# Reordering of the preparation jobs, an earlier third split piece, and constant-one fills moved to other places and engines

A Trainium2 kernel in raw Bass, reviewed for correctness before it was run.

## The reference

~~~python
import numpy as np
import jax
import jax.numpy as jnp
def _softmax(x, axis=-1):
    return jax.nn.softmax(x, axis=axis)
def _gelu(x):
    return jax.nn.gelu(x, approximate=True)
def _silu(x):
    return jax.nn.silu(x)
def _sigmoid(x):
    return jax.nn.sigmoid(x)
def _layernorm(x, axis=-1, eps=1e-05):
    m = jnp.mean(x, axis=axis, keepdims=True)
    v = jnp.var(x, axis=axis, keepdims=True)
    return (x - m) / jnp.sqrt(v + eps)
def _scatter_add(tgt, idx, src, axis=0):
    return tgt.at[idx].add(src)
def _segment_sum(src, seg, n):
    return jax.ops.segment_sum(src, seg, n)
kernel_name = 'mk_cond_resid_d1_seqx_r4_c2baba'
def setup_inputs(seed: int=0):
    np.random.seed(seed)
    _w = jnp.asarray
    def _rec_inputs():
        import jax
        import jax.numpy as jnp
        _rk = jax.random.key(seed)
        x = 7.22e-05 + 1 * jax.random.normal(jax.random.fold_in(_rk, 1), (2, 1024, 256), jnp.float32)
        _lenS = 1024 - jax.random.randint(jax.random.fold_in(_rk, 7), (2,), 0, max(1, 1024 // 4) + 1, jnp.int32)
        _lenS2 = 1024 - jax.random.randint(jax.random.fold_in(_rk, 8), (2,), 0, max(1, 1024 // 4) + 1, jnp.int32)
        cond_2048 = 0.997298 + 0.498944 * jax.random.normal(jax.random.fold_in(_rk, 11), (2, 512), jnp.float32)
        return (x, cond_2048)
    x, cond_2048 = _rec_inputs()
    def _L0_cond_setup():
        import jax, jax.numpy as jnp
        import numpy as np
        EPS_IN = 1e-05
        EPS_DM = 1e-08
        def _dcoef(weight, style):
            return jax.lax.rsqrt(jnp.einsum('oi,bi->bo', jnp.square(weight), jnp.square(style)) + EPS_DM)
        key = jax.random.key(seed)
        ks = jax.random.split(key, 7)
        B, S, H = (8, 256, 256)
        lim = 1.0 / np.sqrt(H)
        u = lambda k, shp: jax.random.uniform(k, shp, jnp.float32, -lim, lim)
        return {'x': jax.random.normal(ks[0], (B, S, H), jnp.float32), 'q_weight': u(ks[1], (H, H)), 'k_weight': u(ks[2], (H, H)), 'v_weight': u(ks[3], (H, H)), 'w_weight': u(ks[4], (H, H)), 'u_weight': u(ks[5], (H, H)), 'styles': jax.random.normal(ks[6], (B, 2 * H), jnp.float32) * 0.5 + 1.0, 'num_heads': 16}
    _L0_cond_all = _L0_cond_setup()
    _L0_cond_in = {k: v for k, v in _L0_cond_all.items() if k in ('q_weight', 'k_weight', 'v_weight', 'w_weight', 'u_weight')}
    del _L0_cond_all
    return {'x': x, 'cond_2048': cond_2048, 'L0_cond_q_weight': _L0_cond_in['q_weight'], 'L0_cond_k_weight': _L0_cond_in['k_weight'], 'L0_cond_v_weight': _L0_cond_in['v_weight'], 'L0_cond_w_weight': _L0_cond_in['w_weight'], 'L0_cond_u_weight': _L0_cond_in['u_weight']}
def reference(x, cond_2048, L0_cond_q_weight, L0_cond_k_weight, L0_cond_v_weight, L0_cond_w_weight, L0_cond_u_weight):
    import jax
    import jax.numpy as jnp
    def _L0_cond_ref(x, q_weight, k_weight, v_weight, w_weight, u_weight, styles, num_heads):
        import jax, jax.numpy as jnp
        import numpy as np
        EPS_IN = 1e-05
        EPS_DM = 1e-08
        def _dcoef(weight, style):
            return jax.lax.rsqrt(jnp.einsum('oi,bi->bo', jnp.square(weight), jnp.square(style)) + EPS_DM)
        B, S, H = x.shape
        nh = num_heads
        d = H // nh
        scale = jnp.asarray(d, x.dtype) ** (-0.5)
        s1 = styles[:, :H]
        s2 = styles[:, H:]
        x = x * s1[:, None, :]
        mu = jnp.mean(x, axis=-1, keepdims=True)
        var = jnp.mean(jnp.square(x - mu), axis=-1, keepdims=True)
        x = (x - mu) * jax.lax.rsqrt(var + EPS_IN)
        q_dc = _dcoef(q_weight, s1)
        k_dc = _dcoef(k_weight, s1)
        v_dc = _dcoef(v_weight, s1)
        w_dc = _dcoef(w_weight, s2)
        u_dc = _dcoef(u_weight, s2)
        def heads(t):
            return t.reshape(B, S, nh, d).transpose(0, 2, 1, 3)
        q = heads(jnp.einsum('bsh,oh->bso', x, q_weight) * q_dc[:, None, :])
        k = heads(jnp.einsum('bsh,oh->bso', x, k_weight) * k_dc[:, None, :])
        v_flat = jnp.einsum('bsh,oh->bso', x, v_weight) * v_dc[:, None, :] * s2[:, None, :]
        skip = v_flat
        v = heads(v_flat)
        attn = jnp.einsum('bhqd,bhkd->bhqk', q, k) * scale
        attn = jax.nn.softmax(attn, axis=-1)
        out = jnp.einsum('bhqk,bhkd->bhqd', attn, v).transpose(0, 2, 1, 3).reshape(B, S, H)
        out = jnp.einsum('bsh,oh->bso', out, w_weight) * w_dc[:, None, :]
        skip = jnp.einsum('bsh,oh->bso', skip, u_weight) * u_dc[:, None, :]
        return out + skip
    x = x + _L0_cond_ref(x, L0_cond_q_weight, L0_cond_k_weight, L0_cond_v_weight, L0_cond_w_weight, L0_cond_u_weight, cond_2048, 16)
    return x
_drawn_inputs = setup_inputs
def setup_inputs(seed=0):
    import zlib
    import numpy as np
    out = dict(_drawn_inputs(seed))
    spreads = {}
    factors = {}
    for name, (base, spread) in spreads.items():
        noise = np.random.default_rng([zlib.crc32(name.encode()), seed]).standard_normal(out[name].shape)
        drawn = base * np.exp(spread * noise) if base else spread * noise
        out[name] = jnp.asarray(drawn.astype(out[name].dtype))
    for name, factor in factors.items():
        out[name] = (out[name] * factor).astype(out[name].dtype)
    return out
~~~

## The kernel before

This version passed the check below.

~~~python
from contextlib import ExitStack
import concourse.bass as bass
from concourse import mybir
F32 = mybir.dt.float32
BF16 = mybir.dt.bfloat16
ALU = mybir.AluOpType
ACT = mybir.ActivationFunctionType
AX = mybir.AxisListType
P = 128
NH = 16
Q, K, V, W, U = range(5)
Q_PIECES = (0, 0, 0, 1, 2, 1)
K_PIECES = (2, 1, 0, 0, 0, 1)
def cond_attention(nc: bass.Bass, x, cond, wq, wk, wv, ww, wu, out):
    B, S, H = x.shape
    D = H // NH
    HH = H // P
    TB = S // P
    NT = B * TB
    G = B * HH
    HG = NH // HH
    PG = HG // 2
    PAIRS = G * PG
    HEADS = 2 * PAIRS
    C = S // 512
    KR = len(Q_PIECES) * D
    ROWS = KR + 3
    VW = 2 * D
    STEPS = TB
    CH = TB * C
    TURN_BEFORE = 7
    EARLY = 3
    RUN = 16 * 3
    SCALE = float(D) ** -0.5
    x_v = x.rearrange("b (t p) h -> p (b t) h", p=P)
    out_v = out.rearrange("b (t p) h -> p (b t) h", p=P)
    w_in = (wq, wk, wv, ww, wu)
    piece_dram = [nc.dram_tensor(n, (G, KR // D, HG * D, S), BF16, kind="Internal").ap()
                  for n in ("q_pieces", "k_pieces")]
    den_dram = nc.dram_tensor("denominators", (HEADS, S), F32, kind="Internal").ap()
    rec_dram = nc.dram_tensor("reciprocals", (HEADS, S), F32, kind="Internal").ap()
    with ExitStack() as ctx:
        def sb(name, shape, dt):
            return ctx.enter_context(nc.sbuf_tensor(name, shape, dt))
        def sem(name):
            return ctx.enter_context(nc.semaphore(name))
        ps = ctx.enter_context(nc.psum_tensor("ps", [P, 8, 512], F32))
        MAX_BANKS, ST_BANK, PV_BANK = 3, 3, 7
        JOB_BANKS = 5
        X = sb("X", [P, NT, H], F32)
        xs = sb("xs", [P, NT, H], F32)
        xT = sb("xT", [P, HH, B * S], F32)
        Vall = sb("Vall", [P, G, TB, P], F32)
        prob = sb("prob", [P, 4, 2, S], F32)
        qst = sb("qst", [P, 4, 2, S], BF16)
        kst = sb("kst", [P, 4, 2, S], BF16)
        vbuf = sb("vbuf", [P, PG, TB, 2, VW], F32)
        ob = sb("ob", [P, 2, 512], F32)
        Wr = sb("Wr", [P, 5, HH, H], F32)
        Wsc = sb("Wsc", [P, 2, HH, H], F32)
        WT = sb("WT", [P, 3, HH, H], F32)
        WUT = sb("WUT", [P, 2, B, HH, H], F32)
        Mb = sb("Mb", [P, B, HH, H], F32)
        shared = sb("shared", [P, 7 * S], F32)
        AT = shared[:, 0:G * S].rearrange("p (g t) -> p g t", g=G)
        RD = shared[:, G * S:(G + 3) * S].rearrange("p (g t) -> p g t", g=3)
        full = shared[:, 0:2 * S].rearrange("p (i t) -> p i t", i=2)
        rest = shared[:, 2 * S:4 * S].rearrange("p (i t) -> p i t", i=2)
        pieces = shared[:, 4 * S:7 * S].bitcast(BF16).rearrange("p (i c t) -> p i c t", i=2, c=3)
        wsty = prob[:].rearrange("p s h t -> p (s h t)")[:, 0:5 * B * HH * H].rearrange("p (i a h) -> p i a h", i=5 * B, a=HH)
        cb = sb("cb", [P, B, 2, H], F32)
        s2col = sb("s2col", [P, B, HH], F32)
        dsum = sb("dsum", [P, 5, B, HH], F32)
        dcoef = sb("dcoef", [P, 5, B, HH], F32)
        vs2 = sb("vs2", [P, B, HH], F32)
        stats = sb("stats", [P, NT, 6], F32)
        mv = sb("mv", [P, NT, 2], F32)
        vareps = sb("vareps", [P, NT], F32)
        rstd = sb("rstd", [P, NT], F32)
        minus_half = sb("minus_half", [P, 5 * G], F32)
        identf = sb("identf", [P, P], F32)
        identb = sb("identb", [P, P], BF16)
        mx = sb("mx", [P, 2, TB, C], F32)
        nm = sb("nm", [P, 2, TB], F32)
        nmr = sb("nmr", [P, 2, 2, TB], F32)
        mpc = sb("mpc", [P, 2, 3, TB], BF16)
        mT = sb("mT", [3 * TB, 4, P], BF16)
        denf = xs[:, 4, 0:S * (HEADS - 4) // P]
        denl = xs[:, 5, 0:S * 2 // P]
        rlast = xs[:, 6:8].rearrange("p a h -> p (a h)")
        yb = xs[:, 0:4]
        warm = sb("warm", [P, 1], F32)
        zeros = sb("zeros", [P, TB], F32)
        x_loaded = [sem(f"x_loaded{i}") for i in range(2 * B)]
        w_loaded = [sem(f"w_loaded{w}") for w in range(5)]
        cond_loaded = [sem(f"cond_loaded{b}") for b in range(B)]
        s2_loaded = sem("s2_loaded")
        ident_ready, consts_ready, pool_own = sem("ident_ready"), sem("consts_ready"), sem("pool_own")
        styled, squared = sem("styled"), sem("squared")
        dcoef_ready, vs2_ready = sem("dcoef_ready"), sem("vs2_ready")
        dve_own, var_ready, rstd_ready, xhat_ready = sem("dve_own"), sem("var_ready"), sem("rstd_ready"), sem("xhat_ready")
        w_scaled = sem("w_scaled")
        job_done, job_emptied = sem("job_done"), sem("job_emptied")
        split_rest, split_last = sem("split_rest"), sem("split_last")
        first_stored = sem("first_stored")
        stored = [sem(f"stored{i}") for i in range(2)]
        stack_loaded = [sem(f"stack_loaded{i}") for i in range(4)]
        chunk_done, max_done, negmax_ready = sem("chunk_done"), sem("max_done"), sem("negmax_ready")
        negmax_split, msplit_own = sem("negmax_split"), sem("msplit_own")
        turned, mrow_copied = sem("turned"), sem("mrow_copied")
        mrow_loaded = [sem(f"mrow_loaded{i}") for i in range(4)]
        st_done, exp_done, pv_done = sem("st_done"), sem("exp_done"), sem("pv_done")
        v_ready, pv_free = sem("v_ready"), sem("pv_free")
        ob_moved = [sem(f"ob_moved{i}") for i in range(2)]
        ones_ready = sem("ones_ready")
        den_loaded, rec_ready, rec_stored, rd_loaded, at_ready = (
            sem("den_loaded"), sem("rec_ready"), sem("rec_stored"), sem("rd_loaded"), sem("at_ready"))
        rd_last, split_second, dcoef_own = sem("rd_last"), sem("split_second"), sem("dcoef_own")
        y_done, y_added = sem("y_done"), sem("y_added")
        y_stored = [sem(f"y_stored{i}") for i in range(4)]
        jobs = [("wt", w) for w in (Q, K, V)]
        jobs += [("xt", t) for t in range(TB // 2)]
        jobs += [("qk", 0, m, c) for m in (Q, K) for c in range(C)]
        jobs += [("v", t) for t in range(TB // 2)]
        jobs += [("xt", t) for t in range(TB // 2, TB)]
        jobs += [("v", TB // 2)] + [("qk", 1, m, c) for m in (Q, K) for c in range(C)]
        jobs += [("wu", 0, 0), ("qk", 2, Q, 0), ("wu", 1, 0), ("qk", 2, Q, 1), ("wu", 0, 1), ("v", TB // 2 + 1)]
        jobs += [("qk", 2, K, 0), ("wu", 1, 1), ("qk", 2, K, 1), ("m", 0), ("v", TB // 2 + 2)]
        jobs += [("qk", 3, m, c) for m in (Q, K) for c in range(C)] + [("v", TB - 1), ("m", 1)]
        FIRST_CHUNK = jobs.index(("qk", 1, Q, 0))
        AFTER = {"qk": 3, "v": 3, "m": 3, "wu": 1}
        REST_LAG, SECOND_LAG, THIRD_LAG = 2, 3, 4
        def chunks_after(n):
            if not FIRST_CHUNK <= n < len(jobs):
                return []
            total = EARLY * CH + 4
            at, upto = (min(total, sum(AFTER.get(j[0], 0) for j in jobs[FIRST_CHUNK:k])) for k in (n, n + 1))
            return [divmod(i, CH) for i in range(at, total if n == len(jobs) - 1 else upto)]
        def product_of(n):
            if 0 <= n < len(jobs) and jobs[n][0] == "qk" and jobs[n][1] and jobs[n][3] == C - 1:
                return qk_index(jobs[n][1], jobs[n][2])
            return None
        def job_bank(n):
            return PV_BANK - (len(jobs) - 1 - n) % JOB_BANKS
        def emptied(eng, n):
            eng.wait_ge(job_emptied, n + 1)
        def qk_index(g, m):
            return 2 * g + m
        LAST_BANKS = (3, 4, 5, 6, 7, 0, 1, 2)
        block = ctx.enter_context(nc.Block())
        @block.sync
        def _(sp):
            halves = range(0, TB, TB // 2)
            sp.dma_start(cb[:, 0], cond[0].rearrange("(s h) -> s h", s=2).partition_broadcast(P)).then_inc(cond_loaded[0], 16)
            for k, t in enumerate(halves):
                sp.dma_start(X[:, t:t + TB // 2], x_v[:, t:t + TB // 2]).then_inc(x_loaded[k], 16)
            sp.dma_start(cb[:, 1], cond[1].rearrange("(s h) -> s h", s=2).partition_broadcast(P)).then_inc(cond_loaded[1], 16)
            sp.dma_start(Wr[:, V], w_in[V].rearrange("(a p) h -> p a h", p=P)).then_inc(w_loaded[V], 16)
            for k, t in enumerate(halves):
                sp.dma_start(X[:, TB + t:TB + t + TB // 2], x_v[:, TB + t:TB + t + TB // 2]).then_inc(x_loaded[2 + k], 16)
            for w in (W, U):
                sp.dma_start(Wr[:, w], w_in[w].rearrange("(a p) h -> p a h", p=P)).then_inc(w_loaded[w], 16)
            for b in range(B):
                with nc.allow_non_contiguous_dma(reason="one style for each partition"):
                    sp.dma_start(s2col[:, b], cond[b, H:2 * H].rearrange("(a p) -> p a", p=P)).then_inc(s2_loaded, 16)
            def store_pieces(g, m, rows, done):
                i = qk_index(g, m)
                for c in range(3):
                    if c == 0:
                        emptied(sp, jobs.index(("qk", g, m, C - 1)))
                    elif c == 1:
                        sp.wait_ge(split_second, i + 1)
                    else:
                        sp.wait_ge(split_last, i + 1)
                    runs = [r for r, k in enumerate((Q_PIECES, K_PIECES)[m]) if k == c]
                    step = runs[1] - runs[0] if len(runs) > 1 else 1
                    dst = piece_dram[m][g, runs[0]:runs[-1] + 1:step, rows].rearrange("r p t -> p r t")
                    src = pieces[rows, i % 2, c:c + 1]
                    sp.dma_start(dst, src.to_broadcast([src.shape[0], len(runs), S])).then_inc(done, 16)
            def load_stacks(g, j):
                for m, stack in ((Q, qst), (K, kst)):
                    for hd in range(2):
                        row = (2 * j + hd) * D
                        sp.dma_start(stack[0:KR, j, hd], piece_dram[m][g, :, row:row + D]).then_inc(stack_loaded[j], 16)
            def move_mrow(h, hg):
                sp.wait_ge(mrow_copied, h + 1)
                sp.dma_start(qst[KR:ROWS, hg // 2, hg % 2].rearrange("c (a t) -> c a t", a=TB),
                             mT[:, hg % 4]).then_inc(mrow_loaded[hg // 2], 16)
            def move_output(g, j):
                sp.wait_ge(pv_free, g * PG + j + 2)
                for hd in range(2):
                    for c in range(C):
                        row = 32 * (2 * hd + c)
                        sp.dma_start(AT[(2 * j + hd) * D:(2 * j + hd + 1) * D, g, c * 512:(c + 1) * 512],
                                     ob[row:row + D, j % 2]).then_inc(ob_moved[j % 2], 16)
                sp.dma_start(den_dram[bass.ds(g * HG + 2 * j, 2)].rearrange("h (c t) -> (h c) t", c=C),
                             ob[D:P:32, j % 2]).then_inc(ob_moved[j % 2], 16)
            first, others = slice(0, 2 * D), slice(2 * D, P)
            for m in (Q, K):
                store_pieces(0, m, first, first_stored)
            sp.wait_ge(first_stored, 2 * RUN)
            load_stacks(0, 0)
            for m in (Q, K):
                store_pieces(0, m, others, stored[m])
            for i in range(2):
                sp.wait_ge(stored[i], RUN)
            load_stacks(0, 1)
            load_stacks(0, 2)
            for g in range(1, G):
                for m in (Q, K):
                    if (g, m) == (2, K):
                        move_mrow(0, 0)
                    if (g, m) == (3, Q):
                        move_mrow(1, 1)
                    store_pieces(g, m, slice(0, P), stored[m])
            for i in range(2):
                sp.wait_ge(stored[i], RUN * G)
            def rows(g, j):
                p = g * PG + j
                move_mrow(2 * p + 2, (2 * j + 2) % HG)
                move_mrow(2 * p + 3, (2 * j + 3) % HG)
            def pair(g, j):
                p = g * PG + j
                rows(g, j)
                sp.wait_ge(st_done, 2 * STEPS * (p + 1) + 1)
                load_stacks(g + (j + 3) // PG, (j + 3) % PG)
                move_output(g, j)
            with sp.Fori(0, G - 1) as g:
                for j in range(PG):
                    pair(g, j)
            def reciprocals(h0, n, tile, k):
                flat = den_dram[h0:h0 + n].rearrange("h t -> (h t)").rearrange("(p f) -> p f", p=P)
                back = rec_dram[h0:h0 + n].rearrange("h t -> (h t)").rearrange("(p f) -> p f", p=P)
                sp.dma_start(tile, flat).then_inc(den_loaded, 16)
                sp.wait_ge(rec_ready, k + 1)
                sp.dma_start(back, tile).then_inc(rec_stored, 16)
                sp.wait_ge(rec_stored, 16 * (k + 1))
            def spread(h, n, slot):
                sp.dma_start(RD[h % HG * D:(h % HG + n) * D, slot],
                             rec_dram[h:h + n].unsqueeze(1).to_broadcast([n, D, S])).then_inc(rd_loaded, 16)
            rows(G - 1, 0)
            sp.wait_ge(st_done, 2 * STEPS * ((G - 1) * PG + 1) + 1)
            load_stacks(G - 1, 3)
            move_output(G - 1, 0)
            rows(G - 1, 1)
            move_output(G - 1, 1)
            for i in range(2):
                sp.wait_ge(ob_moved[i], 16 * 5 * (2 * G - 1))
            rows(G - 1, 2)
            reciprocals(0, HEADS - 4, denf, 0)
            for g in range(G - 1):
                spread(g * HG, HG, g)
            move_output(G - 1, 2)
            sp.wait_ge(ob_moved[0], 16 * 5 * 2 * G)
            reciprocals(HEADS - 4, 2, denl, 1)
            sp.wait_ge(at_ready, 1)
            spread((G - 1) * HG, 6, 0)
            move_output(G - 1, 3)
            sp.wait_ge(rec_ready, 3)
            for hd in range(2):
                for c in range(C):
                    row = 32 * (2 * hd + c) + D
                    sp.dma_start(RD[(6 + hd) * D:(7 + hd) * D, 0, c * 512:(c + 1) * 512],
                                 rlast[row:row + D]).then_inc(rd_last, 16)
        @block.gpsimd
        def _(pool):
            own = 0
            nc.gpsimd.memset(identf[:], 0.0).then_inc(pool_own, 1)
            nc.gpsimd.memset(zeros[:], 0.0)
            nc.gpsimd.memset(minus_half[:], -0.5).then_inc(pool_own, 1)
            pool.wait_ge(pool_own, 2)
            nc.gpsimd.affine_select(out=identf[:], in_=identf[:], compare_op=ALU.not_equal, fill=1.0, base=0,
                                    pattern=[[-1, P]], channel_multiplier=1).then_inc(pool_own, 1)
            pool.wait_ge(pool_own, 3)
            nc.gpsimd.tensor_copy(identb[:], identf[:]).then_inc(ident_ready, 1)
            def inverse_roots(b):
                t = slice(b * TB // 2, (b + 1) * TB // 2)
                pool.wait_ge(var_ready, b + 1)
                nc.gpsimd.tensor_scalar(vareps[:, t], mv[:, t, 1], 1e-5, None, ALU.add).then_inc(pool_own, 1)
                pool.wait_ge(pool_own, 4 + b)
                nc.gpsimd.tensor_tensor(rstd[:, t], vareps[:, t], minus_half[:, 0:TB // 2], ALU.pow).then_inc(rstd_ready, 1)
            def demodulate(w0, n, k):
                at = slice(w0, w0 + n)
                sums, roots = (a[:, at].rearrange("p w b a -> p (w b a)") for a in (dsum, dcoef))
                pool.wait_ge(squared, G * (w0 + n))
                nc.gpsimd.tensor_scalar(sums, sums, 1e-8, None, ALU.add).then_inc(dcoef_own, 1)
                pool.wait_ge(dcoef_own, k + 1)
                nc.gpsimd.tensor_tensor(roots, sums, minus_half[:, 0:G * n], ALU.pow).then_inc(dcoef_ready, 1)
            inverse_roots(0)
            inverse_roots(1)
            demodulate(Q, 2, 0)
            inverse_roots(2)
            inverse_roots(3)
            pool.wait_ge(rstd_ready, 2 * B)
            nc.gpsimd.memset(kst[KR:ROWS], 1.0).then_inc(ones_ready, 1)
            pool.wait_ge(ones_ready, 1)
            nc.gpsimd.memset(vbuf[:], 1.0).then_inc(ones_ready, 1)
            demodulate(V, 3, 1)
            pool.wait_ge(dcoef_ready, 2)
            pool.wait_ge(s2_loaded, 32)
            nc.gpsimd.tensor_tensor(vs2[:].rearrange("p b a -> p (b a)"), dcoef[:, V].rearrange("p b a -> p (b a)"),
                                    s2col[:].rearrange("p b a -> p (b a)"), ALU.mult).then_inc(vs2_ready, 1)
            def split_max(h, hb):
                pool.wait_ge(negmax_ready, h + 1)
                nc.gpsimd.tensor_tensor(mpc[:, hb, 0], nm[:, hb], zeros[:], ALU.add).then_inc(msplit_own, 1)
                pool.wait_ge(msplit_own, 4 * h + 1)
                nc.gpsimd.tensor_tensor(nmr[:, hb, 0], nm[:, hb], mpc[:, hb, 0], ALU.subtract).then_inc(msplit_own, 1)
                pool.wait_ge(msplit_own, 4 * h + 2)
                nc.gpsimd.tensor_tensor(mpc[:, hb, 1], nmr[:, hb, 0], zeros[:], ALU.add).then_inc(msplit_own, 1)
                pool.wait_ge(msplit_own, 4 * h + 3)
                nc.gpsimd.tensor_tensor(nmr[:, hb, 1], nmr[:, hb, 0], mpc[:, hb, 1], ALU.subtract).then_inc(msplit_own, 1)
                pool.wait_ge(msplit_own, 4 * h + 4)
                nc.gpsimd.tensor_tensor(mpc[:, hb, 2], nmr[:, hb, 1], zeros[:], ALU.add).then_inc(negmax_split, 1)
            def values(g, j):
                nc.gpsimd.tensor_copy(vbuf[:, j, :, :, 0:D],
                                      Vall[:, g, :, 2 * j * D:2 * (j + 1) * D].rearrange("p t (h d) -> p t h d", h=2)
                                      ).then_inc(v_ready, 1)
            for n in range(len(jobs) + THIRD_LAG):
                job = jobs[n] if n < len(jobs) else ()
                if job == ("v", TB // 2 - 1):
                    emptied(pool, n)
                    pool.wait_ge(ones_ready, 2)
                    values(0, 0)
                for h, i in chunks_after(n):
                    if i == CH - 1:
                        split_max(h, h % 2)
                i = product_of(n - THIRD_LAG)
                if i is not None:
                    pool.wait_ge(split_second, i + 1)
                    nc.gpsimd.tensor_tensor(pieces[:, i % 2, 2], rest[:, i % 2], pieces[:, i % 2, 1],
                                            ALU.subtract).then_inc(split_last, 1)
            emptied(pool, jobs.index(("v", TB - 1)))
            with pool.Fori(0, G - 1) as g:
                for j in range(PG):
                    p = g * PG + j
                    split_max(2 * p + 3, 1)
                    values(g + (j + 1) // PG, (j + 1) % PG)
                    split_max(2 * p + 4, 0)
            for j in range(PG - 1):
                p = (G - 1) * PG + j
                if 2 * p + 3 < HEADS:
                    split_max(2 * p + 3, 1)
                values(G - 1, j + 1)
                if 2 * p + 4 < HEADS:
                    split_max(2 * p + 4, 0)
        @block.vector
        def _(dve):
            own = [0]
            def after(ins):
                own[0] += 1
                ins.then_inc(dve_own, 1)
                dve.wait_ge(dve_own, own[0])
            def norm_stats(k):
                t = slice(k * TB // 2, (k + 1) * TB // 2)
                dve.wait_ge(x_loaded[k], 16)
                after(nc.vector.tensor_tensor(xs[:, t], X[:, t], cb[:, k // 2, 0:1].to_broadcast([P, TB // 2, H]), ALU.mult))
                for i in range(t.start, t.stop):
                    last = nc.vector.bn_stats(stats[:, i], xs[:, i])
                after(last)
                for i in range(t.start, t.stop):
                    last = nc.vector.bn_aggr(mv[:, i], stats[:, i])
                last.then_inc(var_ready, 1)
            def norm_apply(k):
                dve.wait_ge(rstd_ready, k + 1)
                for i in range(k * TB // 2, (k + 1) * TB // 2):
                    nc.vector.tensor_scalar(xs[:, i], xs[:, i], mv[:, i, 0:1], rstd[:, i:i + 1],
                                            ALU.subtract, ALU.mult).then_inc(xhat_ready, 1)
            def style(n, w, b):
                dve.wait_ge(w_loaded[w], 16)
                part = 0 if w in (Q, K, V) else 1
                nc.vector.tensor_tensor(wsty[:, n], Wr[:, w], cb[:, b, part:part + 1].to_broadcast([P, HH, H]),
                                        ALU.mult).then_inc(styled, 1)
            dve.wait_ge(cond_loaded[0], 16)
            norm_stats(0)
            norm_stats(1)
            dve.wait_ge(cond_loaded[1], 16)
            norm_apply(0)
            style(0, Q, 0)
            style(1, Q, 1)
            norm_apply(1)
            style(2, K, 0)
            style(3, K, 1)
            norm_stats(2)
            norm_stats(3)
            def reduce_chunk(h, i, hb):
                bank = (i if i < TURN_BEFORE else i + 1) % MAX_BANKS
                dve.wait_ge(chunk_done, h * CH + i + 1)
                nc.vector.tensor_reduce(mx[:, hb, i // C, i % C:i % C + 1], ps[:, bank], AX.X, ALU.max).then_inc(max_done, 1)
                if i == CH - 1:
                    dve.wait_ge(max_done, (h + 1) * CH)
                    nc.vector.tensor_reduce(nm[:, hb], mx[:, hb], AX.X, ALU.max, negate=True).then_inc(negmax_ready, 1)
            def split_rest_of(i, n):
                emptied(dve, n)
                if i >= 2:
                    dve.wait_ge(split_last, i - 1)
                nc.vector.tensor_tensor(rest[:, i % 2], full[:, i % 2], pieces[:, i % 2, 0],
                                        ALU.subtract).then_inc(split_rest, 1)
            for n in range(len(jobs) + REST_LAG):
                job = jobs[n] if n < len(jobs) else ("",)
                if job == ("v", 0):
                    norm_apply(2)
                    norm_apply(3)
                if job[0] == "xt" and 0 <= job[1] - TB // 2 < 3:
                    for k in (2 * (job[1] - TB // 2) + 4, 2 * (job[1] - TB // 2) + 5):
                        style(k, k // B, k % B)
                if job[0] == "qk" and job[1] == 0 and job[3] == C - 1:
                    i = qk_index(0, job[2])
                    split_rest_of(i, n)
                    dve.wait_ge(split_rest, i + 1)
                    nc.vector.tensor_copy(pieces[:, i % 2, 1], rest[:, i % 2]).then_inc(split_second, 1)
                    dve.wait_ge(split_second, i + 1)
                    nc.vector.tensor_tensor(pieces[:, i % 2, 2], rest[:, i % 2], pieces[:, i % 2, 1],
                                            ALU.subtract).then_inc(split_last, 1)
                i = product_of(n - REST_LAG)
                if i is not None:
                    split_rest_of(i, n - REST_LAG)
                for h, i in chunks_after(n):
                    reduce_chunk(h, i, h % 2)
            for i in range(4, CH):
                reduce_chunk(EARLY, i, EARLY % 2)
            with dve.Fori(0, (HEADS - EARLY - 1) // 2) as r:
                for k in range(2):
                    for i in range(CH):
                        reduce_chunk(2 * r + (EARLY + 1 + k), i, k)
            def add(t, bank):
                dve.wait_ge(y_done, t + 1)
                if t >= 4:
                    dve.wait_ge(y_stored[t % 4], 16 * (t // 4))
                nc.vector.tensor_tensor(yb[:, t % 4], ps[:, bank, 0:H], X[:, t], ALU.add).then_inc(y_added, 1)
            dve.wait_ge(den_loaded, 16)
            nc.vector.reciprocal(denf, denf).then_inc(rec_ready, 1)
            for g in range(G - 1):
                dve.wait_ge(rd_loaded, 16 * (G - 1))
                nc.vector.tensor_tensor(AT[:, g], AT[:, g], RD[:, g], ALU.mult).then_inc(at_ready, 1)
            dve.wait_ge(den_loaded, 32)
            nc.vector.reciprocal(denl, denl).then_inc(rec_ready, 1)
            dve.wait_ge(pv_free, PAIRS + 1)
            nc.vector.reciprocal(rlast, ob[:, (PAIRS - 1) % 2]).then_inc(rec_ready, 1)
            for t in range(TB):
                add(t, t % 3)
            dve.wait_ge(rd_loaded, 16 * G)
            dve.wait_ge(rd_last, 64)
            for i in range(2):
                dve.wait_ge(ob_moved[i], 80 * 2 * G)
            nc.vector.tensor_tensor(AT[:, G - 1], AT[:, G - 1], RD[:, 0], ALU.mult).then_inc(at_ready, 1)
            for t in range(TB, NT):
                add(t, LAST_BANKS[t - TB])
        @block.scalar
        def _(act):
            act.dma_start(Wr[:, Q], w_in[Q].rearrange("(a p) h -> p a h", p=P)).then_inc(w_loaded[Q], 16)
            act.dma_start(Wr[:, K], w_in[K].rearrange("(a p) h -> p a h", p=P)).then_inc(w_loaded[K], 16)
            act.wait_ge(ident_ready, 1)
            nc.scalar.activation(warm[:], identf[:, 0:1], ACT.Exp).then_inc(pv_free, 1)
            def squares(n, w, b):
                act.wait_ge(styled, n + 1)
                for a in range(HH):
                    nc.scalar.activation(wsty[:, n, a], wsty[:, n, a], ACT.Square,
                                         accum_out=dsum[:, w, b, a:a + 1]).then_inc(squared, 1)
            def copy_mrow(h, hq):
                act.wait_ge(turned, h + 1)
                nc.scalar.copy(mT[:, hq], ps[0:3 * TB, TURN_BEFORE % MAX_BANKS].bitcast(BF16)[:, 0:P]).then_inc(mrow_copied, 1)
            def exps(n, s):
                for hd in range(2):
                    act.wait_ge(st_done, 2 * n + hd + 1)
                    if not isinstance(n, int) or n >= 4:
                        act.wait_ge(pv_done, n - 3)
                    nc.scalar.activation(prob[:, s % 4, hd], ps[:, ST_BANK + 2 * hd:ST_BANK + 2 * hd + 2].rearrange("p c t -> p (c t)"),
                                         ACT.Exp, scale=SCALE).then_inc(exp_done, 1)
            for n in range(len(jobs) + SECOND_LAG):
                if n == len(jobs) - 1:
                    act.wait_ge(squared, 5 * B * HH)
                    exps(0, 0)
                i = product_of(n - SECOND_LAG)
                if i is not None:
                    act.wait_ge(split_rest, i + 1)
                    nc.scalar.copy(pieces[:, i % 2, 1], rest[:, i % 2]).then_inc(split_second, 1)
                if n >= len(jobs):
                    continue
                job = jobs[n]
                for k in {3: (0, 1), 5: (2,), 7: (3,), 15: (4,), 16: (5, 6), 17: (7,), 18: (8, 9)}.get(n, ()):
                    squares(k, k // B, k % B)
                bank = job_bank(n)
                act.wait_ge(job_done, n + 1)
                if job[0] == "wt":
                    nc.scalar.copy(WT[:, job[1]].rearrange("p a o -> p (a o)"), ps[:, bank]).then_inc(job_emptied, 1)
                if job[0] == "xt":
                    nc.scalar.copy(xT[:, :, job[1] * 2 * P:(job[1] + 1) * 2 * P],
                                   ps[:, bank].rearrange("p (a t) -> p a t", a=HH)).then_inc(job_emptied, 1)
                if job[0] == "qk":
                    _, g, m, c = job
                    i = qk_index(g, m)
                    act.wait_ge(dcoef_ready, 1)
                    if i >= 2:
                        act.wait_ge(split_rest, i - 1)
                        act.wait_ge(stored[m], RUN * g)
                    col = slice(c * 512, (c + 1) * 512)
                    scale = dcoef[:, m, g // HH, g % HH:g % HH + 1]
                    nc.scalar.activation(full[:, i % 2, col], ps[:, bank], ACT.Copy, scale=scale)
                    nc.scalar.activation(pieces[:, i % 2, 0, col], ps[:, bank], ACT.Copy, scale=scale).then_inc(job_emptied, 1)
                if job[0] == "v":
                    t = job[1] * 2
                    b = t // TB
                    nc.scalar.copy(Vall[:, b * HH:(b + 1) * HH, t % TB:t % TB + 2],
                                   ps[:, bank].rearrange("p (t a o) -> p a t o", t=2, a=HH)).then_inc(job_emptied, 1)
                if job[0] == "wu":
                    _, i, b = job
                    act.wait_ge(vs2_ready, 1)
                    for a in range(HH):
                        last = nc.scalar.activation(WUT[:, i, b, a], ps[:, bank, a * H:(a + 1) * H], ACT.Copy,
                                                    scale=vs2[:, b, a:a + 1])
                    last.then_inc(job_emptied, 1)
                if job[0] == "m":
                    nc.scalar.copy(Mb[:, job[1]].rearrange("p a o -> p (a o)"), ps[:, bank]).then_inc(job_emptied, 1)
                ahead = jobs[n + 2] if n + 2 < len(jobs) else ("",)
                if ahead[0] == "wu":
                    _, i, b = ahead
                    act.wait_ge(dcoef_ready, 2)
                    for a in range(HH):
                        last = nc.scalar.activation(Wsc[:, i, a], Wr[:, W + i, a], ACT.Copy,
                                                    scale=dcoef[:, W + i, b, a:a + 1])
                    last.then_inc(w_scaled, 1)
                for h, i in chunks_after(n):
                    if i == TURN_BEFORE and h:
                        copy_mrow(h - 1, (h - 1) % 4)
            def pair(i, half, p, last_m):
                for s in range(1, STEPS):
                    exps(p * STEPS + s, s)
                    if s == 1 and (last_m is None or 2 * p + 2 <= last_m):
                        copy_mrow(2 * p + 2, (2 * half + 2) % 4)
                    if s == 5 and (last_m is None or 2 * p + 3 <= last_m):
                        copy_mrow(2 * p + 3, (2 * half + 3) % 4)
                if last_m is None or p < PAIRS - 1:
                    exps((p + 1) * STEPS, 0)
                act.wait_ge(pv_done, (p + 1) * STEPS)
                if last_m is None or p >= 2:
                    act.wait_ge(ob_moved[half], 80 * i)
                nc.scalar.copy(ob[:, half], ps[:, PV_BANK]).then_inc(pv_free, 1)
            for p in range(2):
                pair(0, p, p, HEADS - 1)
            with act.Fori(1, PAIRS // 2 - 1) as i:
                for half in range(2):
                    pair(i, half, 2 * i + half, None)
            for p in (PAIRS - 2, PAIRS - 1):
                pair(p // 2, p % 2, p, HEADS - 1)
            for t in range(NT):
                act.wait_ge(y_added, t + 1)
                act.dma_start(out_v[:, t], yb[:, t % 4]).then_inc(y_stored[t % 4], 16)
            for i in range(4):
                act.wait_ge(y_stored[i], 16 * NT // 4)
        @block.tensor
        def _(pe):
            def form_chunk(h, i, slot, hd, first):
                bank = (i if i < TURN_BEFORE else i + 1) % MAX_BANKS
                if i == TURN_BEFORE + 2:
                    if not (isinstance(h, int) and h == 0):
                        pe.wait_ge(mrow_copied, h)
                    else:
                        pe.wait_ge(max_done, 6)
                else:
                    need = {0: -1, 1: 0, 2: -2, TURN_BEFORE: i - 1, TURN_BEFORE + 1: i - 1}.get(i, i - 2)
                    if not first or i >= 3:
                        pe.wait_ge(max_done, h * CH + need)
                qt, kc = divmod(i, C)
                nc.tensor.matmul(ps[:, bank], qst[0:KR, slot, hd, qt * P:(qt + 1) * P],
                                 kst[0:KR, slot, hd, kc * 512:(kc + 1) * 512], start=True, stop=True).then_inc(chunk_done, 1)
            def turn_max(h, hb, own_chunks):
                pe.wait_ge(negmax_split, h + 1)
                pe.wait_ge(max_done, own_chunks)
                nc.tensor.transpose(ps[0:3 * TB, TURN_BEFORE % MAX_BANKS].bitcast(BF16)[:, 0:P],
                                    mpc[:, hb].rearrange("p c t -> p (c t)"), identb[:]).then_inc(turned, 1)
            def chunk(h, i, slot, hd, first=False):
                if i == TURN_BEFORE and not first:
                    turn_max(h - 1, 1 - hd, h * CH + TURN_BEFORE - 2)
                form_chunk(h, i, slot, hd, first)
            def stack_ready(g, j):
                pe.wait_ge(stack_loaded[j], 64 * (g + 1))
            def half_scores(n, s, slot, hd):
                if not isinstance(n, int) or n >= 1:
                    pe.wait_ge(exp_done, 2 * n + hd - 1)
                for c in range(C):
                    last = nc.tensor.matmul(ps[:, ST_BANK + 2 * hd + c], kst[0:ROWS, slot, hd, s * P:(s + 1) * P],
                                            qst[0:ROWS, slot, hd, c * 512:(c + 1) * 512], start=True, stop=True)
                last.then_inc(st_done, 1)
            pe.wait_ge(ident_ready, 1)
            for n, job in enumerate(jobs):
                bank = job_bank(n)
                if n == len(jobs) - 1:
                    for k in range(n - JOB_BANKS + 1, n):
                        emptied(pe, k)
                    pe.wait_ge(ones_ready, 1)
                    pe.wait_ge(mrow_loaded[0], 32)
                    half_scores(0, 0, 0, 0)
                    half_scores(0, 0, 0, 1)
                if n >= JOB_BANKS:
                    emptied(pe, n - JOB_BANKS)
                if job[0] == "wt":
                    w = job[1]
                    pe.wait_ge(w_loaded[w], 16)
                    for a in range(HH):
                        for o in range(HH):
                            last = nc.tensor.transpose(ps[:, bank, a * H + o * P:a * H + (o + 1) * P],
                                                       Wr[:, w, o, a * P:(a + 1) * P], identf[:])
                if job[0] == "xt":
                    t = 2 * job[1]
                    pe.wait_ge(xhat_ready, t + 2)
                    for a in range(HH):
                        for o in range(2):
                            last = nc.tensor.transpose(ps[:, bank, a * H + o * P:a * H + (o + 1) * P],
                                                       xs[:, t + o, a * P:(a + 1) * P], identf[:])
                if job[0] == "qk":
                    _, g, m, c = job
                    b, half = divmod(g, HH)
                    if (m, c) == (Q, 0):
                        emptied(pe, jobs.index(("xt", (b + 1) * TB // 2 - 1)))
                    for a in range(HH):
                        last = nc.tensor.matmul(ps[:, bank], WT[:, m, a, half * P:(half + 1) * P],
                                                xT[:, a, b * S + c * 512:b * S + (c + 1) * 512],
                                                start=(a == 0), stop=(a == HH - 1))
                if job[0] == "v":
                    t = 2 * job[1]
                    emptied(pe, jobs.index(("xt", job[1])))
                    for o in range(2):
                        for a in range(HH):
                            last = nc.tensor.matmul(ps[:, bank, o * H:(o + 1) * H], xT[:, a, (t + o) * P:(t + o + 1) * P],
                                                    WT[:, V, a], start=(a == 0), stop=(a == HH - 1))
                if job[0] == "wu":
                    _, i, b = job
                    pe.wait_ge(w_scaled, 2 * b + i + 1)
                    for a in range(HH):
                        for o in range(HH):
                            last = nc.tensor.transpose(ps[:, bank, a * H + o * P:a * H + (o + 1) * P],
                                                       Wsc[:, i, o, a * P:(a + 1) * P], identf[:])
                if job[0] == "m":
                    b = job[1]
                    emptied(pe, jobs.index(("wu", 1, b)))
                    for o in range(HH):
                        for a in range(HH):
                            last = nc.tensor.matmul(ps[:, bank, o * H:(o + 1) * H], Wr[:, V, a, o * P:(o + 1) * P],
                                                    WUT[:, 1, b, a], start=(a == 0), stop=(a == HH - 1))
                last.then_inc(job_done, 1)
                for h, i in chunks_after(n):
                    if i == 0 and h % 2 == 0:
                        if h < 4:
                            stack_ready(0, h // 2)
                    chunk(h, i, h // 2, h % 2, first=(h == 0))
            def weigh_values(n, s, j):
                pe.wait_ge(exp_done, 2 * n + 2)
                for hd in range(2):
                    for c in range(C):
                        row = 32 * (2 * hd + c)
                        last = nc.tensor.matmul(ps[row:row + VW, PV_BANK], vbuf[:, j, s, hd],
                                                prob[:, s % 4, hd, c * 512:(c + 1) * 512],
                                                start=(s == 0), stop=(s == STEPS - 1), tile_position=(0, row))
                last.then_inc(pv_done, 1)
            def step(g, j, s, final):
                p = g * PG + j
                n = p * STEPS + s
                k = 2 * j + 3 + s // 4
                head_chunks = [(g * HG + k, (k % HG) // 2, k % 2, 4 * (s % 4) + i) for i in range(4)]
                if final and k >= HG:
                    head_chunks = []
                if s == 0:
                    pe.wait_ge(mrow_loaded[j], 32 * (g + 1))
                if s == 4 and head_chunks:
                    stack_ready(g + k // HG, (k % HG) // 2)
                half_scores(n, s, j, 0)
                for h, slot, hd, i in head_chunks[:1]:
                    chunk(h, i, slot, hd)
                half_scores(n, s, j, 1)
                for h, slot, hd, i in head_chunks[1:3]:
                    chunk(h, i, slot, hd)
                if s == 1:
                    pe.wait_ge(v_ready, p + 1)
                    pe.wait_ge(pv_free, p + 1)
                if s >= 1:
                    weigh_values(n - 1, s - 1, j)
                elif not (isinstance(p, int) and p == 0):
                    weigh_values(n - 1, STEPS - 1, (j - 1) % PG)
                if final and k == HG and s == 5:
                    turn_max(HEADS - 1, 1, HEADS * CH)
                for h, slot, hd, i in head_chunks[3:]:
                    chunk(h, i, slot, hd)
            emptied(pe, len(jobs) - 1)
            def group(g, final):
                for j in range(PG):
                    for s in range(1, STEPS):
                        step(g, j, s, final)
                    if j < PG - 1:
                        step(g, j + 1, 0, final)
                    elif not final:
                        step(g + 1, 0, 0, False)
                    else:
                        weigh_values(PAIRS * STEPS - 1, STEPS - 1, PG - 1)
            with pe.Fori(0, G - 1) as g:
                group(g, False)
            group(G - 1, True)
            def part(t, bank, chunks):
                b = t // TB
                for a in chunks:
                    if a < HH:
                        left, right = xT[:, a, t * P:(t + 1) * P], Mb[:, b, a]
                    else:
                        left, right = AT[:, b * HH + a - HH, (t % TB) * P:(t % TB + 1) * P], WUT[:, 0, b, a - HH]
                    last = nc.tensor.matmul(ps[:, bank, 0:H], left, right, start=(a == 0), stop=(a == 2 * HH - 1))
                return last
            pe.wait_ge(at_ready, G - 1)
            for t in range(TB):
                if t >= 3:
                    pe.wait_ge(y_added, t - 2)
                part(t, t % 3, range(2 * HH)).then_inc(y_done, 1)
            pe.wait_ge(pv_free, PAIRS + 1)
            for i, bank in enumerate(LAST_BANKS):
                if bank < 3:
                    pe.wait_ge(y_added, TB)
                part(TB + i, bank, range(2 * HH - 1))
            pe.wait_ge(at_ready, G)
            for i, bank in enumerate(LAST_BANKS):
                part(TB + i, bank, [2 * HH - 1]).then_inc(y_done, 1)
_INS = ["x", "cond_2048", "L0_cond_q_weight", "L0_cond_k_weight", "L0_cond_v_weight", "L0_cond_w_weight",
        "L0_cond_u_weight"]
_OUTS = [((2, 1024, 256), "float32")]
def kernel(**inputs):
    import numpy as _np
    import concourse.bacc as _bacc
    from concourse import mybir as _mybir
    from concourse.bass_utils import run_bass_kernel_spmd as _run
    nc = _bacc.Bacc("TRN2", target_bir_lowering=False, num_devices=1)
    arrays, args = {}, []
    for name in _INS:
        a = _np.ascontiguousarray(inputs[name])
        arrays[f"in_{name}_dram"] = a
        args.append(nc.dram_tensor(f"in_{name}_dram", a.shape, _mybir.dt.from_np(a.dtype), kind="ExternalInput").ap())
    for i, (shape, dtype) in enumerate(_OUTS):
        dt = _mybir.dt.from_np(_np.dtype(dtype))
        args.append(nc.dram_tensor(f"out_{i}_dram", shape, dt, kind="ExternalOutput").ap())
    cond_attention(nc, *args)
    r = _run(nc, [arrays], core_ids=[0])
    got = tuple(r.results[0][f"out_{i}_dram"] for i in range(len(_OUTS)))
    return got[0]
~~~

## The change

The change smooths the preparation phase of the attention kernel. The projection, value and weight jobs are interleaved so that the Q and K products of groups 2 and 3 have other work between one product and the next, and GpSimd forms the third bf16 piece one job slot earlier and ahead of the max split. The constant-one rows of `kst` are now filled by VectorE in two halves, and `vbuf` is filled by GpSimd at the very start. Each fill has its own semaphore, and GpSimd no longer does both fills between `inverse_roots(3)` and `demodulate(V, 3, 1)`.

~~~diff
--- before.py
+++ after.py
@@ -111,9 +111,9 @@
         mrow_loaded = [sem(f"mrow_loaded{i}") for i in range(4)]
         st_done, exp_done, pv_done = sem("st_done"), sem("exp_done"), sem("pv_done")
         v_ready, pv_free = sem("v_ready"), sem("pv_free")
         ob_moved = [sem(f"ob_moved{i}") for i in range(2)]
-        ones_ready = sem("ones_ready")
+        k_ones_ready, v_ones_ready = sem("k_ones_ready"), sem("v_ones_ready")
         den_loaded, rec_ready, rec_stored, rd_loaded, at_ready = (
             sem("den_loaded"), sem("rec_ready"), sem("rec_stored"), sem("rd_loaded"), sem("at_ready"))
         rd_last, split_second, dcoef_own = sem("rd_last"), sem("split_second"), sem("dcoef_own")
         y_done, y_added = sem("y_done"), sem("y_added")
@@ -123,14 +123,14 @@
         jobs += [("qk", 0, m, c) for m in (Q, K) for c in range(C)]
         jobs += [("v", t) for t in range(TB // 2)]
         jobs += [("xt", t) for t in range(TB // 2, TB)]
         jobs += [("v", TB // 2)] + [("qk", 1, m, c) for m in (Q, K) for c in range(C)]
-        jobs += [("wu", 0, 0), ("qk", 2, Q, 0), ("wu", 1, 0), ("qk", 2, Q, 1), ("wu", 0, 1), ("v", TB // 2 + 1)]
-        jobs += [("qk", 2, K, 0), ("wu", 1, 1), ("qk", 2, K, 1), ("m", 0), ("v", TB // 2 + 2)]
-        jobs += [("qk", 3, m, c) for m in (Q, K) for c in range(C)] + [("v", TB - 1), ("m", 1)]
+        jobs += [("wu", 0, 0), ("v", TB // 2 + 1), ("wu", 1, 0), ("qk", 2, Q, 0), ("wu", 0, 1), ("qk", 2, Q, 1)]
+        jobs += [("v", TB // 2 + 2), ("qk", 2, K, 0), ("wu", 1, 1), ("qk", 2, K, 1), ("m", 0)]
+        jobs += [("qk", 3, Q, 0), ("qk", 3, Q, 1), ("v", TB - 1), ("qk", 3, K, 0), ("qk", 3, K, 1), ("m", 1)]
         FIRST_CHUNK = jobs.index(("qk", 1, Q, 0))
         AFTER = {"qk": 3, "v": 3, "m": 3, "wu": 1}
-        REST_LAG, SECOND_LAG, THIRD_LAG = 2, 3, 4
+        REST_LAG, SECOND_LAG, THIRD_LAG = 2, 3, 3
         def chunks_after(n):
             if not FIRST_CHUNK <= n < len(jobs):
                 return []
             total = EARLY * CH + 4
@@ -272,8 +272,9 @@
             nc.gpsimd.affine_select(out=identf[:], in_=identf[:], compare_op=ALU.not_equal, fill=1.0, base=0,
                                     pattern=[[-1, P]], channel_multiplier=1).then_inc(pool_own, 1)
             pool.wait_ge(pool_own, 3)
             nc.gpsimd.tensor_copy(identb[:], identf[:]).then_inc(ident_ready, 1)
+            nc.gpsimd.memset(vbuf[:], 1.0).then_inc(v_ones_ready, 1)
             def inverse_roots(b):
                 t = slice(b * TB // 2, (b + 1) * TB // 2)
                 pool.wait_ge(var_ready, b + 1)
                 nc.gpsimd.tensor_scalar(vareps[:, t], mv[:, t, 1], 1e-5, None, ALU.add).then_inc(pool_own, 1)
@@ -290,12 +291,8 @@
             inverse_roots(1)
             demodulate(Q, 2, 0)
             inverse_roots(2)
             inverse_roots(3)
-            pool.wait_ge(rstd_ready, 2 * B)
-            nc.gpsimd.memset(kst[KR:ROWS], 1.0).then_inc(ones_ready, 1)
-            pool.wait_ge(ones_ready, 1)
-            nc.gpsimd.memset(vbuf[:], 1.0).then_inc(ones_ready, 1)
             demodulate(V, 3, 1)
             pool.wait_ge(dcoef_ready, 2)
             pool.wait_ge(s2_loaded, 32)
             nc.gpsimd.tensor_tensor(vs2[:].rearrange("p b a -> p (b a)"), dcoef[:, V].rearrange("p b a -> p (b a)"),
@@ -318,18 +315,18 @@
             for n in range(len(jobs) + THIRD_LAG):
                 job = jobs[n] if n < len(jobs) else ()
                 if job == ("v", TB // 2 - 1):
                     emptied(pool, n)
-                    pool.wait_ge(ones_ready, 2)
+                    pool.wait_ge(v_ones_ready, 1)
                     values(0, 0)
-                for h, i in chunks_after(n):
-                    if i == CH - 1:
-                        split_max(h, h % 2)
                 i = product_of(n - THIRD_LAG)
                 if i is not None:
                     pool.wait_ge(split_second, i + 1)
                     nc.gpsimd.tensor_tensor(pieces[:, i % 2, 2], rest[:, i % 2], pieces[:, i % 2, 1],
                                             ALU.subtract).then_inc(split_last, 1)
+                for h, i in chunks_after(n):
+                    if i == CH - 1:
+                        split_max(h, h % 2)
             emptied(pool, jobs.index(("v", TB - 1)))
             with pool.Fori(0, G - 1) as g:
                 for j in range(PG):
                     p = g * PG + j
@@ -369,8 +366,9 @@
                 dve.wait_ge(w_loaded[w], 16)
                 part = 0 if w in (Q, K, V) else 1
                 nc.vector.tensor_tensor(wsty[:, n], Wr[:, w], cb[:, b, part:part + 1].to_broadcast([P, HH, H]),
                                         ALU.mult).then_inc(styled, 1)
+            nc.vector.memset(kst[KR:ROWS, 0:2], 1.0).then_inc(k_ones_ready, 1)
             dve.wait_ge(cond_loaded[0], 16)
             norm_stats(0)
             norm_stats(1)
             dve.wait_ge(cond_loaded[1], 16)
@@ -402,8 +400,10 @@
                     norm_apply(3)
                 if job[0] == "xt" and 0 <= job[1] - TB // 2 < 3:
                     for k in (2 * (job[1] - TB // 2) + 4, 2 * (job[1] - TB // 2) + 5):
                         style(k, k // B, k % B)
+                if job == ("qk", 0, Q, 0):
+                    nc.vector.memset(kst[KR:ROWS, 2:4], 1.0).then_inc(k_ones_ready, 1)
                 if job[0] == "qk" and job[1] == 0 and job[3] == C - 1:
                     i = qk_index(0, job[2])
                     split_rest_of(i, n)
                     dve.wait_ge(split_rest, i + 1)
@@ -586,9 +586,9 @@
                 bank = job_bank(n)
                 if n == len(jobs) - 1:
                     for k in range(n - JOB_BANKS + 1, n):
                         emptied(pe, k)
-                    pe.wait_ge(ones_ready, 1)
+                    pe.wait_ge(k_ones_ready, 2)
                     pe.wait_ge(mrow_loaded[0], 32)
                     half_scores(0, 0, 0, 0)
                     half_scores(0, 0, 0, 1)
                 if n >= JOB_BANKS:
~~~

## The check

The check is the build for the chip, then a run in the instruction-level simulator with its race detector on. The run must end, and the outputs must be finite and agree with the reference within bounds. The ways it can end:

A. it passes
B. a data race: two accesses to the same memory (SBUF, PSUM or DRAM) that nothing orders, a PSUM bank conflict among them
C. a semaphore race: a wait that different increments can meet, or an increment or clear that is not ordered with a wait and can change what the wait sees
D. deadlock or hang: instructions wait on each other for ever, whether the build finds the cycle, the simulator stops, or the run times out
E. NaN or inf turns up in an output or on the way
F. wrong values: finite, but they differ from the reference by more than the check allows
G. a read of memory that was never written or still holds another tile's data, or an access out of bounds
H. the build refuses the kernel: no space, an operand or instruction that the hardware rules do not allow, or a check of the builder such as low-precision accumulation
I. the chip stops the program with an error

## The review, before the run

**Ones in `kst`.** VectorE writes `kst[KR:ROWS, 0:2]` first of all and `kst[KR:ROWS, 2:4]` at job `("qk", 0, Q, 0)`, which occurs once, at n=7. Each adds one to `k_ones_ready`. PE waits `pe.wait_ge(k_ones_ready, 2)` before its first `kst[0:ROWS]` read, so it needs both increments and no partial count can satisfy it. Earlier chunk matmuls read only `kst[0:KR]`, and stack loads write only `0:KR`; rows 96–98 are disjoint. Start partition 96 with three rows is the same slice as before.

**Ones in `vbuf`.** The Trainium skill's "GPSIMD Engine Reference" says consecutive Pool instructions are not a barrier between cores. `pool.wait_ge(v_ones_ready, 1)` still precedes `values(0, 0)`. PE reads `vbuf` only after `v_ready`, so the fill is ordered transitively. Nothing aliases `vbuf`. All uses of `ones_ready` are replaced.

**Dropped `rstd_ready` wait on Pool.** Later Pool code reads neither `rstd` nor `vareps`. `pool_own` counts stay 3 and then 4+b, because the new memset uses another semaphore.

**New job list.** It still has 41 entries, with every v, qk, wu and m job once. From 24: wu00, v5, wu10, qk2Q0, wu01, qk2Q1, v6, qk2K0, wu11, qk2K1, m0, qk3Q0, qk3Q1, v7, qk3K0, qk3K1, m1.
- The wu order matches `2 * b + i + 1` for `w_scaled`. `Wsc[:, 0]` is rewritten at ACT n=26, after job 24; `Wsc[:, 1]` at n=30, after job 26.
- m0 (34) and m1 (40) follow wu10 (26) and wu11 (32).
- Job 40 stays on bank 7, with 36–39 on banks 3–6. The loop over `emptied(pe, k)` covers those four before the first scores.
- Chunks over 20–39 sum to 36+9+4+3=52, exactly `EARLY * CH + 4`, so no chunk is lost or doubled.

**Least trusted: the split chain across DVE, ACT, Pool and SP.** Products i=2..7 end at jobs 21, 23, 29, 33, 36, 39.
- DVE forms rest at n=23, 25, 31, 35, 38, 41. ACT copies the second piece, and Pool subtracts the third, at n=24, 26, 32, 36, 39, 42. All loop ranges reach these.
- For groups 2 and 3, ACT needs `stored[m]` at 27 (third of i=2 at 24), 31 (third of i=3 at 26), 35 (third of i=4 at 32) and 38 (third of i=5 at 36). Each producer is earlier.
- DVE's `split_last` needs for i=4..7 are counts 3..6, from Pool n=24, 26, 32, 36. All are earlier than DVE n=31, 35, 38, 41.
- `split_max` of heads 0, 1, 2 runs at n=25, 33, 38. PE turns head 0 at 29 and head 1 at 35. Pool order is third 2, max 0, third 3, third 4, max 1, third 5, max 2, third 6, third 7, and none waits on a later step.
- ACT copies the turned rows at 29 and 35. PE needs them for chunk 9 at n=30 and 36.
- SP needs the first row copy before `store_pieces(2, K)` and the second before `store_pieces(3, Q)`. Both come before PE's `mrow_loaded[0]` wait at job 40. No cycle.

**Reuse of `full`, `rest`, `pieces`.** ACT's `split_rest >= i-1` and `stored[m] >= RUN*g` protect `full` and `pieces`. `split_last >= i-1` protects `rest`. Third follows second through `split_second`, so the shorter lag removes no ordering. `AT` overlays `full` and `rest`, but `move_output` starts only after all `stored` counts reach `RUN * G`, which implies `split_last` 8.

**Values.** Pool waits for v7 at its new index 37 through `jobs.index` before the loop, so all of `Vall` is written.

**Numerics, shapes, PSUM flags.** Operands and start flags are unchanged; each job still evacuates its own bank. One extra semaphore fits.

Chances: A 93%, B 2%, C 1%, D 2%, E 0.5%, F 0.5%, G 0.5%, H 0.4%, I 0.1%.

Forecast: A

## The result

The version passed the check.

## Why

The version passed. Trip numbers below are counted from the printed job list: 0–23 keep their places and 24–40 are the reordered lines.

**Ones in `kst`.** VectorE fills slots 0–1 at its start and slots 2–3 at `("qk", 0, Q, 0)`, job 7, which occurs once. PE reads rows 96–98 only after `pe.wait_ge(k_ones_ready, 2)`, so both increments are needed. Chunk matmuls and stack loads use `0:KR`. A wait of 1 would have covered only the first half and left slots 2–3 to indirect ordering (not run).

**Ones in `vbuf`.** The fill and the overwriting `values(0, 0)` are both on GpSimd, with `pool.wait_ge(v_ones_ready, 1)` between them. PE follows through `v_ready`.

**Third piece.** Products 2–7 end at jobs 21, 23, 29, 33, 36 and 39.
- `REST_LAG` 2 and `SECOND_LAG` 3 put rest on VectorE at 23, 25, 31, 35, 38, 41 and the second piece on ScalarE at 24, 26, 32, 36, 39, 42.
- `THIRD_LAG` 3 puts the third on GpSimd at those same trip numbers. The loops are on different engines, so `pool.wait_ge(split_second, i + 1)` orders the two, not the lag.
- That wait also carries ScalarE's earlier `act.wait_ge(stored[m], RUN * g)`, so GpSimd cannot overwrite a `pieces` slot that is still being stored.
- ScalarE meets the `stored` waits for groups 2 and 3 at jobs 27, 31, 35 and 38. The thirds they depend on come at 24, 26, 32 and 36.

**Max split.** `split_max` falls at 25, 33 and 38. No trip has both a third and a max, so swapping the two blocks inside GpSimd's loop does not by itself alter the order here. With the old job list and lag 4, max 0 and third 2 shared trip 25 and the max went first; now the third goes first.

**Max rows.** PE turns heads 0 and 1 at 29 and 35, and ScalarE copies in the same trips. SP's row moves precede `store_pieces(2, K)` and `store_pieces(3, Q)`. PE needs both at job 40.

**Weight jobs.** The `wu` entries stand at 24, 26, 28 and 32 in the order `2 * b + i + 1` expects. Swapping jobs 26 and 28 would hang (not run). In code order, PE at job 26 would wait for `w_scaled` 3. ScalarE gives the third increment in trip 26, behind `act.wait_ge(job_done, n + 1)` for that same job. PE would wait for ScalarE and ScalarE for PE.

**Banks and chunks.** There are still 41 jobs; the last five sit on banks 3–7, and `emptied(pe, k)` for 36–39 comes before the first scores on banks 3–6. The early chunks total 52, the place from which the steady loop goes on with head 3, chunk 4.

The single pass does not show which waits are necessary, how much slack the lags have, or whether the new order is faster.

## On a chip

The simulator pass says nothing measured about a chip run, neither the time gained nor freedom from PSUM collisions under real timing. The Trainium skill's "PSUM — Partial Sum Buffer" says that two engines on one bank and quadrant at once raise an error instead of being arbitrated. By the code, bank reuse among the preparation jobs and early chunks is held by `job_emptied`, `max_done` and, after a turn, `mrow_copied`; no chip run is shown.

## The review in hindsight

The forecast was right. The deciding step was numbering the jobs and then placing rest, second, third, max and `stored` waits on that one scale, which showed each producer ahead of its consumer and GpSimd never waiting on a step that needs its own later work.

One reason was weaker than it looks. The review says the chunks sum to 52, "so no chunk is lost or doubled". The sum is right, but the protection is in `chunks_after`: `min(total, ...)` caps the count, and `total if n == len(jobs) - 1 else upto` gives any remainder to the last job. Another sum would have moved chunks, not lost them.

The review also stated that `Wsc` is rewritten after the job that reads it without quoting the line that makes it so, `act.wait_ge(job_done, n + 1)`. The conclusion holds. Nor did it mention that swapping the two blocks in GpSimd's loop has no effect in this plan, since thirds and maxes never share a trip.

## What to carry to other kernels

When a job list that several engines walk is reordered, number the new list and recompute every derived trip: lagged steps, look-ahead steps, and waits whose count assumes an order, such as `2 * b + i + 1`. Before shortening a lag between engines, check that a semaphore, and not the lag, orders the steps, and that no engine then waits on a step that needs its own later work. When one fill is split in two, or a shared semaphore is split, check that each wait count covers every part its readers touch.
